# A change to a kernel

A Trainium2 kernel in raw Bass. Each change is traced through the code before it is run; then its result is given, and at the end why.

## The kernel

This version passes the check below. Parts that the changes do not touch are left out, as marked.

~~~python
from contextlib import ExitStack
import concourse.bass as bass
from concourse import mybir
ALU = mybir.AluOpType
ACT = mybir.ActivationFunctionType
F32 = mybir.dt.float32
F32R = mybir.dt.float32r
I32 = mybir.dt.int32
# ... lines 9 to 16 stand in the diff
    even = parts // 16 * 16
    eng.dma_start(out[0:even], in_[0:even]).then_inc(sem, 16)
    eng.dma_start(out[even:parts], in_[even:parts]).then_inc(sem, 16)
# ... lines 20 to 26 left out
def gps_layer(nc, x, src, dst, gnn_w, attn_l, attn_r, wq, wkv, wproj, bproj,
              gate_w, gate_b, w1, b1, w2, b2, out):
    N, D = x.shape
    H, DH = attn_l.shape
    E, _, F = w1.shape
    QH = 8
    QD = D // QH
    KC = D // P
    T, J = 125, 4
    TS = T * J
    NS = N // TS
    assert NS * TS == N and NS % 2 == 1
    CAP = -(-5 * N // (4 * E))
    T3 = 124
    TS3 = T3 * J
    ST = -(-CAP // TS3)
    ROWS = ST * TS3
    NF = F // P
    HW = DH + E
# ... lines 46 to 56 stand in the diff
    def ps_in(stack, name, shape):
        return stack.enter_context(nc.psum_tensor(name, shape, F32))
    def sem_in(stack, name):
        return stack.enter_context(nc.semaphore(name))
    def tok(t, s, w):
        return t[bass.ds(s * TS, TS), :].rearrange("(p j) w -> p j w", j=J)
# ... lines 63 to 67 left out
    with base:
        def sb(name, shape, dt=F32):
            return sb_in(base, name, shape, dt)
        ident = sb("ident", [P, P])
        mhalf = sb("mhalf", [P, J])
        x_sb = sb("x_sb", [T, 2, J, D])
        wv_t = sb("wv_t", [P, KC, D])
        wp_t = sb("wp_t", [P, KC, MW])
# ... lines 76 to 81 stand in the diff
        late = ExitStack()
        q_all = sb_in(late, "q_all", [P, KC, N])
        with ExitStack() as ph, nc.Block() as block:
            def sb1(name, shape, dt=F32):
                return sb_in(ph, name, shape, dt)
# ... lines 87 to 96 left out
            wx_f = sb1("wx_f", [P, KC, XW])
            wx_hi = sb1("wx_hi", [P, KC, XW], F32R)
            wx_lo = sb1("wx_lo", [P, KC, XW], F32R)
            wq_hi = sb1("wq_hi", [P, KC, D], F32R)
# ... lines 101 to 107 stand in the diff
            xn = sb1("xn", [T, J, D])
            xn_hi = sb1("xn_hi", [T, 2, J, GW], F32R)
            xn_lo = sb1("xn_lo", [T, 2, J, GW], F32R)
            xt_hi = sb1("xt_hi", [P, KC, TS], F32R)
# ... lines 112 to 132 left out
            s_const1 = sem_in(ph, "s_const1")
# ... lines 134 to 141 stand in the diff
            s_x_in1 = sem_in(ph, "s_x_in1")
            s_stats = sem_in(ph, "s_stats")
# ... lines 144 to 170 left out
            def _(sp):
                def load_x(s, par):
                    split_dma(sp, x_sb[:, par, :, :], tok(x, s, D), T, x_in[par])
# ... lines 174 to 182 left out
                def step(s, par, h, last, load):
# ... lines 184 to 188 left out
                    sp.dma_start(tok(table_l, s, H), tab_sb[:, par, :, TW:TW + H]).then_inc(tab_out[par], 16)
# ... lines 190 to 194 left out
                step(NS - 3, 0, (NS - 3) // 2, False, True)
                step(NS - 2, 1, 0, False, False)
# ... lines 197 to 203 stand in the diff
                pool.wait_ge(s_ident0, 1)
                nc.gpsimd.affine_select(out=ident[:, :], in_=ident[:, :], compare_op=ALU.not_equal, fill=1.0,
# ... lines 206 to 220 stand in the diff
                    passed(pool, s_pool_passed)
                    nc.gpsimd.tensor_scalar(rstd[:, :], mv[:, :, 1], EPS, None, ALU.add).then_inc(s_var_ready, 1)
                    pool.wait_ge(s_var_ready, s + 1)
# ... lines 224 to 237 stand in the diff
                    act.wait_ge(s_xn_ready, s + 1)
                    act.activation(xn_hi[:, par, :, 0:D], xn[:, :, :], ACT.Copy).then_inc(s_xnhi_ready, 1)
# ... lines 240 to 246 left out
                act.activation(wg_t, psG[1][:, :].rearrange("p (c o) -> p c o", c=KC), ACT.Copy).then_inc(s_wgt, 1)
                act.wait_ge(s_wa, 4)
                act.wait_ge(s_prep, 6)
                act.activation(wx_hi[:, :, :], wx_f[:, :, :], ACT.Copy).then_inc(s_wsplit, 1)
                def step(s, par, h, last):
                    act.wait_ge(s_t_done, s + 1)
                    for c in range(KC):
                        act.activation(xt_hi[:, c, :], psT[c][:, 0:TS], ACT.Copy).then_inc(s_hit_done, 1)
# ... lines 255 to 279 left out
            def _(dve):
# ... lines 281 to 341 left out
                for n in range(2):
# ... lines 343 to 346 left out
                    nc.vector.tensor_reduce(wx_f[:, :, H * HW + n * H:H * HW + (n + 1) * H],
                                            wprod[:, :, :].rearrange("p c (h d) -> p c h d", h=H),
                                            axis=AX.X, op=ALU.add).then_inc(s_wa, 1)
# ... lines 350 to 495 left out
        with ExitStack() as ph, nc.Block() as block:
            def sb2(name, shape, dt=F32):
                return sb_in(ph, name, shape, dt)
# ... lines 499 to 516 left out
            before = sb2("before", [P, T])
# ... lines 518 to 524 stand in the diff
            gx = sb2("gx", [T, 2, J, TW])
            gl = sb2("gl", [T, 2, J, H])
            qp = sb2("qp", [P, KC, TS])
# ... lines 528 to 532 left out
            pr2 = sb2("pr2", [T, J, 2, HW])
# ... lines 534 to 540 stand in the diff
            rstd = sb2("rstdb", [T, J])
# ... lines 542 to 545 left out
            lsum = sb2("lsum", [T, J])
            wmax = sb2("wmax", [T, J])
            oh = sb2("oh", [T, J, E])
            cum = sb2("cum", [T, J + 1, E])
            pos = sb2("pos", [T, J, E])
# ... lines 551 to 561 stand in the diff
            s_idx_in1 = sem_in(ph, "s_idx_in1")
            s_gat0 = sem_in(ph, "s_gat0")
# ... lines 564 to 571 stand in the diff
            s_dve_setup = sem_in(ph, "s_dve_setup")
# ... lines 573 to 580 left out
            s_den_max = sem_in(ph, "s_den_max")
# ... lines 582 to 588 left out
            s_stats2 = sem_in(ph, "s_stats2")
# ... lines 590 to 596 left out
            s_route = sem_in(ph, "s_route")
# ... lines 598 to 607 stand in the diff
                with eng.Fori(1, (NS - 3) // 2) as i:
                    step(2 * i, 0, i, 2)
                    step(2 * i + 1, 1, i, 2)
                step(NS - 3, 0, (NS - 3) // 2, 2)
# ... lines 612 to 614 left out
            def _(sp):
# ... lines 616 to 626 left out
                sp.dma_start(gate_bc[:, :], gate_b.rearrange("(a e) -> a e", a=1).partition_broadcast(T))\
# ... lines 628 to 634 stand in the diff
                        load(s + 2, par)
                over_steps(sp, step)
# ... lines 637 to 643 stand in the diff
                    pool.wait_ge(idx_in[par], 32 * n)
                    passed(pool, s_pool_passed)
                    for j in range(J):
                        pool.indirect_dma_start(out=gl[:, par, j, :], out_offset=None, in_=table_l,
                                                in_offset=bass.IndirectOffsetOnAxis(ap=isrc[:, par, j:j + 1], axis=0))\
                            .then_inc(gat[par], 16)
                    for j in range(J):
                        pool.indirect_dma_start(out=gx[:, par, j, :], out_offset=None, in_=table,
                                                in_offset=bass.IndirectOffsetOnAxis(ap=idst[:, par, j:j + 1], axis=0))\
                            .then_inc(gat[par], 16)
# ... lines 654 to 657 left out
                nc.gpsimd.memset(before[:, :], 1.0).then_inc(s_c_set, 1)
                pool.wait_ge(s_c_set, 1)
                for j in range(J):
                    for c in range(KC):
                        at = spread_at[:, j, c, :].rearrange("p (h d) -> p h d", d=QD)
                        nc.gpsimd.affine_select(out=at, in_=at, compare_op=ALU.not_equal, fill=1.0,
                                                base=-(j * (P // J) + c * (QH // KC)),
                                                pattern=[[-1, QH // KC], [0, QD]], channel_multiplier=1)
                nc.gpsimd.affine_select(out=before[:, :], in_=before[:, :], compare_op=ALU.is_gt, fill=0.0,
                                        base=0, pattern=[[1, T]], channel_multiplier=-1)
                nc.gpsimd.memset(ones[:, :], 1.0)
# ... lines 669 to 695 stand in the diff
                for c in range(KC):
                    act.wait_ge(s_gt_mm, KC)
                    act.activation(gt_sb[:, c, :], psB[c][:, 0:D], ACT.Copy).then_inc(s_gt_sb_done, 1)
                for c in range(KC):
                    act.wait_ge(s_mixw_mm, KC)
                    act.activation(mix_w[:, c, :], psM[:, KC + c, 0:MW], ACT.Copy).then_inc(s_mixw_set, 1)
                def att_exp(s):
                    act.wait_ge(s_att, NATT * s + 4)
                    act.activation(att2[:, :, :], att2[:, :, :], ACT.Exp).then_inc(s_att_exp, 1)
                def root(s):
                    act.wait_ge(s_aggr2, J * (s + 1))
                    act.wait_ge(s_rstd2, s)
                    act.activation(std[:, :], mv[:, :, 1], ACT.Sqrt, bias=eps2[:, :]).then_inc(s_std2, 1)
# ... lines 709 to 719 stand in the diff
            @block.vector
            def _(dve):
# ... lines 722 to 766 left out
                def att_sum(s, par):
# ... lines 768 to 774 left out
                    dve.wait_ge(s_att, NATT * s + 7)
                    nc.vector.tensor_tensor(pr[:, :, :, :],
                                            gx[:, par, :, 0:H * HW].rearrange("p j (h w) -> p j h w", h=H),
                                            wide(att2[:, :, :], HW), ALU.mult).then_inc(s_pr, 1)
                    dve.wait_ge(s_pr, NPR * s + 1)
                    nc.vector.tensor_tensor(pr2[:, :, :, :], pr[:, :, 0:2, :], pr[:, :, 2:4, :], ALU.add).then_inc(s_pr, 1)
                    dve.wait_ge(s_pr, NPR * s + 2)
                    nc.vector.tensor_tensor(pr4[:, :, :], pr2[:, :, 0, :], pr2[:, :, 1, :], ALU.add).then_inc(s_pr, 1)
                def base_of(s, par, n):
                    dve.wait_ge(s_pr, NPR * (s + 1))
                    dve.wait_ge(x_in[par], 32 * n)
                    nc.vector.tensor_tensor(xg[:, :, :].rearrange("p j (h d) -> p j h d", h=H),
                                            x_sb[:, par, :, :].rearrange("p j (h d) -> p j h d", h=H),
                                            pr4[:, :, 0:DH].rearrange("p j (a d) -> p j a d", a=1)
                                            .broadcast_to([T, J, H, DH]), ALU.add).then_inc(s_xg_done, 1)
                    nc.vector.tensor_tensor(lb[:, :, :], pr4[:, :, DH:HW],
                                            xl_all[:, bass.ds(s, 1), :, :].rearrange("p a j e -> p (a j) e"), ALU.add)\
                      .then_inc(s_lb_done, 1)
# ... lines 793 to 810 stand in the diff
                    for j in range(J):
                        nc.vector.bn_aggr(mv[:, j, :], st6[:, j, :]).then_inc(s_aggr2, 1)
                def logits(s):
                    dve.wait_ge(s_std2, s + 1)
                    nc.vector.reciprocal(rstd[:, :], std[:, :]).then_inc(s_rstd2, 1)
                    dve.wait_ge(s_rstd2, s + 1)
                    dve.wait_ge(s_lg, NLG * s + 1)
                    nc.vector.tensor_tensor(lg[:, :, :], lg[:, :, :], wide(rstd[:, :], E), ALU.mult).then_inc(s_lg, 1)
                    dve.wait_ge(s_lg, NLG * s + 2)
                    nc.vector.tensor_tensor(lg[:, :, :], lg[:, :, :], gate_bc[:, :].rearrange("p (a e) -> p a e", a=1)
                                            .broadcast_to([T, J, E]), ALU.add).then_inc(s_lg, 1)
                def choose(s):
                    dve.wait_ge(s_lg, NLG * (s + 1))
                    nc.vector.tensor_reduce(lmax[:, :], lg[:, :, :], axis=AX.X, op=ALU.max).then_inc(s_route, 1)
                    dve.wait_ge(s_route, NROUTE * s + 1)
                    nc.vector.tensor_tensor(eqm[:, :, :], lg[:, :, :], wide(lmax[:, :], E), ALU.is_equal).then_inc(s_route, 1)
                    nc.vector.tensor_tensor(lex[:, :, :], lg[:, :, :], wide(lmax[:, :], E), ALU.subtract).then_inc(s_route, 1)
                    dve.wait_ge(s_route, NROUTE * s + 2)
                    nc.vector.tensor_tensor(eqm[:, :, :], eqm[:, :, :], desc[:, :, :], ALU.mult).then_inc(s_route, 1)
                    dve.wait_ge(s_route, NROUTE * s + 4)
                    nc.vector.tensor_reduce(wmax[:, :], eqm[:, :, :], axis=AX.X, op=ALU.max).then_inc(s_route, 1)
                    dve.wait_ge(s_route, NROUTE * s + 5)
                    nc.vector.tensor_tensor(oh[:, :, :], eqm[:, :, :], wide(wmax[:, :], E), ALU.is_equal).then_inc(s_route, 1)
                    nc.vector.tensor_scalar(limit[:, :], wmax[:, :], -float(ROWS), float(E * ROWS + CAP), ALU.mult, ALU.add)\
                      .then_inc(s_route, 1)
                    for j in range(J):
                        dve.wait_ge(s_route, NROUTE * s + 6)
# ... lines 838 to 862 stand in the diff
                        den_of(s + 1)
                    logits(s)
# ... lines 865 to 873 stand in the diff
                dve.wait_ge(s_bg_mm, 1)
                nc.vector.tensor_copy(b_col[:, :, :], psD[:, 256:256 + 2 * KC].rearrange("p (c n) -> p c n", c=KC))\
# ... lines 876 to 890 left out
                nc.vector.tensor_copy(ones_r[:, :], ones[0:2, :]).then_inc(s_dve_setup, 1)
                q_scaled(0)
                att_scores(0, 0, 1)
# ... lines 894 to 899 stand in the diff
                    for fc in range(KC):
                        ins = nc.tensor.transpose(psB[c][:, fc * P:(fc + 1) * P], g_sb[:, fc, c * P:(c + 1) * P],
                                                  ident[:, :])
# ... lines 903 to 908 stand in the diff
                            ins = nc.tensor.matmul(psD[:, 0:T], ksum_at[:, c, j, :], q_all[:, c, bass.ds(s * TS + j * T, T)],
# ... lines 910 to 922 left out
                pe.wait_ge(s_den_max, 1)
# ... lines 924 to 943 left out
                def mix(s):
                    pe.wait_ge(s_qp_done, KC * (s + 1))
                    pe.wait_ge(s_x2_ready, 2 * s)
                    if not (isinstance(s, int) and s == 0):
                        pe.wait_ge(s_lg, NLG * s - 2)
                    for j in range(J):
                        nc.tensor.matmul(psM[0:T, j, 0:MW], ones_r[:, :], bias_hl[:, :], start=True, stop=False)
                        for kc in range(KC):
                            ins = nc.tensor.matmul(psM[0:T, j, 0:MW], qp[:, kc, j * T:(j + 1) * T], mix_w[:, kc, :],
# ... lines 953 to 968 stand in the diff
                        q_ksum(s + 2)
# ... lines 970 to 972 left out
                pe.wait_ge(s_dve_setup, 9)
# ... lines 974 to 979 stand in the diff
            def sb3(name, shape, dt=F32):
                return sb_in(ph, name, shape, dt)
            NG = E * ST
            wraw = sb3("wraw", [P, KC * F + NF * D])
# ... lines 984 to 986 left out
            w1_lo = sb3("w1_lo", [P, KC, F], F32R)
            w2_hi = sb3("w2_hi", [P, NF, D], F32R)
            w2_lo = sb3("w2_lo", [P, NF, D], F32R)
# ... lines 990 to 996 stand in the diff
            rstd = sb3("rstdc", [T3, J])
            nmr = sb3("nmrc", [T3, J])
            eps_c = sb3("eps_c", [P, 1])
            xn3 = sb3("xn3", [T3, J, D])
# ... lines 1001 to 1005 left out
            yb = sb3("yb", [T3, J, D])
            ys = sb3("ys", [T3, J, D])
            top = sb3("top", [T3, J, D])
            bottom = sb3("bottom", [T3, J, D])
# ... lines 1010 to 1016 stand in the diff
            s_b_in = sem_in(ph, "s_b_in")
# ... lines 1018 to 1026 left out
            s_xr_in3 = sem_in(ph, "s_xr_in3")
            s_stats = sem_in(ph, "s_stats")
# ... lines 1029 to 1043 left out
            s_limits_done = sem_in(ph, "s_limits_done")
            s_fin_done = sem_in(ph, "s_fin_done")
# ... lines 1046 to 1052 stand in the diff
            s_b1_t = sem_in(ph, "s_b1_t")
            s_b1_set = sem_in(ph, "s_b1_set")
            xr_in, sc = [s_xr_in0, s_xr_in1, s_xr_in2, s_xr_in3], [s_sc0, s_sc1]
# ... lines 1056 to 1061 left out
            def is_first(e, st):
                return isinstance(e, int) and e == 0 and st == 0
            @block.sync
            def _(sp):
                def load_w(e):
                    w1e = w1[bass.ds(e, 1), :, :].rearrange("a (c p) f -> p (a c) f", p=P)
# ... lines 1068 to 1113 stand in the diff
                    act.wait_ge(s_w_in, 32 * n)
                    act.activation(w1_hi[:, :, f * P:(f + 1) * P], w1_raw[:, :, f * P:(f + 1) * P], ACT.Copy)\
                       .then_inc(s_w1hi, 1)
                def split_w2(f, n):
                    act.wait_ge(s_w_in, 32 * n)
                    act.activation(w2_hi[:, f, :], w2_raw[:, f, :], ACT.Copy).then_inc(s_w2hi, 1)
                def root(g):
                    act.wait_ge(s_aggr, J * (g + 1))
                    act.wait_ge(s_rstd_ready, g)
                    act.activation(std[:, :], mv[:, :, 1], ACT.Sqrt, bias=eps_c[0:T3, :]).then_inc(s_std_ready, 1)
                def normal(g, slot):
# ... lines 1125 to 1131 stand in the diff
                    act.wait_ge(s_t_done, g + 1)
                    for c in range(KC):
                        act.activation(xt_hi[:, par, c, :], psX[c][:, 0:TS3], ACT.Copy).then_inc(s_hit, 1)
# ... lines 1135 to 1139 left out
                act.activation(b1_sb[:, :], psY[0][0][:, 0:E * NF], ACT.Copy).then_inc(s_b1_set, 1)
# ... lines 1141 to 1154 stand in the diff
                        g, par = ST * e + st, st % 2
                        end = last and st == ST - 1
                        for f in range(NF):
# ... lines 1158 to 1162 left out
                            act.activation(h_hi[:, f % 4, :], psH[f % 2][:, 0:TS3], ACT.Relu,
                                           bias=b1_sb[:, bass.ds(e * NF + f, 1)]).then_inc(s_hhi_ready, 1)
                            act.activation(hf[:, f % 4, :], psH[f % 2][:, 0:TS3], ACT.Relu,
                                           bias=b1_sb[:, bass.ds(e * NF + f, 1)]).then_inc(s_hf_ready, 1)
                            if is_first(e, st):
                                split_w2(f, 1)
# ... lines 1169 to 1175 stand in the diff
                                high_t(g + 1, 1 - par)
                            if st == ST - 1 and not last:
# ... lines 1178 to 1181 left out
                            if st == 0 and f < LAG and not is_first(e, 0):
                                act.wait_ge(s_w2_mm, NF * g - LAG + f + 1)
# ... lines 1184 to 1190 stand in the diff
                def split_w1(f, n):
                    dve.wait_ge(s_w1hi, NF * (n - 1) + f + 1)
                    nc.vector.tensor_tensor(w1_lo[:, :, f * P:(f + 1) * P], w1_raw[:, :, f * P:(f + 1) * P],
                                            w1_hi[:, :, f * P:(f + 1) * P].bitcast(F32), ALU.subtract).then_inc(s_w1lo, 1)
                def split_w2(f, n):
                    dve.wait_ge(s_w2hi, NF * (n - 1) + f + 1)
# ... lines 1197 to 1205 stand in the diff
                    for j in range(J):
                        nc.vector.bn_aggr(mv[:, j, :], st6[:, j, :]).then_inc(s_aggr, 1)
                def scales(g):
                    dve.wait_ge(s_std_ready, g + 1)
                    nc.vector.reciprocal(rstd[:, :], std[:, :]).then_inc(s_rstd_ready, 1)
# ... lines 1211 to 1213 left out
                def low_t(g, par):
                    for c in range(KC):
                        dve.wait_ge(s_hit, KC * g + c + 1)
                        nc.vector.tensor_tensor(xt_lo[:, par, c, :], psX[c][:, 0:TS3], xt_hi[:, par, c, :].bitcast(F32),
                                                ALU.subtract).then_inc(s_lot, 1)
# ... lines 1219 to 1231 left out
                def finite(n):
# ... lines 1233 to 1235 left out
                    dve.wait_ge(s_o_ready, n - 1)
                    nc.vector.tensor_tensor(yc[:, :, :], top[:, :, :], bottom[:, :, :], ALU.subtract).then_inc(s_yz_done, 1)
                def keep_finite(n):
                    dve.wait_ge(s_yz_done, n)
                    dve.wait_ge(s_fin_done, n)
                    passed(dve, s_dve_passed)
# ... lines 1242 to 1250 stand in the diff
                    dve.wait_ge(s_w2_mm, NF * n)
                    for pair in range(2):
                        nc.vector.tensor_tensor(yb[:, 2 * pair:2 * pair + 2, :],
                                                psY[par][pair][0:T3, :].rearrange("p (j d) -> p j d", j=2),
                                                b2_bc[:, bass.ds(e, 1), :].broadcast_to([T3, 2, D]),
                                                ALU.add).then_inc(s_yb_done, 1)
                def body(e, last):
                    for st in range(ST):
# ... lines 1259 to 1261 left out
                        for f in range(NF):
# ... lines 1263 to 1268 left out
                            nc.vector.tensor_tensor(h_lo[:, f % 4, :], hf[:, f % 4, :], h_hi[:, f % 4, :].bitcast(F32),
                                                    ALU.subtract).then_inc(s_hlo_ready, 1)
# ... lines 1271 to 1372 left out
    out = nc.dram_tensor("out_0", arrays["in_x"].shape, _mybir.dt.float32, kind="ExternalOutput").ap()
# ... lines 1374 to 1376 left out
~~~

## The check

Each version is built for the chip and then run in the instruction-level simulator with its race detector on. The run must end, and the outputs must be finite and agree with the reference within bounds. A version can fail by a data race, a semaphore race, a deadlock, NaN or inf, wrong values, a read of memory that it has not written, or a refusal by the build. The simulator fills memory that was never written with NaN and refuses most reads of bytes that still belong to an earlier tile. The race detector takes semaphore waits and drains, with what follows from them, as order. Queue order serves between TensorE's matmuls and transposes, except in the row-tile case below; on another engine it does not order a compute instruction's write after an earlier compute instruction's read, whatever the distance. It also counts as data races, when nothing orders them, two engines on one PSUM bank and 32-partition quadrant, reads included; two matmuls from different row tiles of one tiling mode into one bank and quadrant; and two Pool instructions in which different Q7 cores both read or both write the same 16 partitions, the cores being counted from each operand's start partition. A wait on an engine's compute instruction covers its earlier compute instructions. Most reads of SBUF or PSUM bytes last written under another tensor's name are refused, padding included.

## Change 1, to the kernel above

~~~diff
--- before.py
+++ after.py
@@ -9,8 +9,8 @@
 AX = mybir.AxisListType
 P = 128
 EPS = 1e-5
-FAR = 60000.0
 BIG = 1000000.0
+ROUND = 12582912.0
 def passed(eng, sem):
     eng.sem_inc(sem)
 def split_dma(eng, out, in_, parts, sem):
@@ -46,11 +46,10 @@
     TW = H * HW + H
     XW = TW + H + E
     MW = D + E
-    RW = D + 4
     GW = D + 2
     table = nc.dram_tensor("graph_table", [N, TW], F32, kind="Internal").ap()
     table_l = nc.dram_tensor("alpha_l_table", [N, H], F32, kind="Internal").ap()
-    rows = nc.dram_tensor("expert_rows", [E * ROWS, RW], F32, kind="Internal").ap()
+    NB = E * ROWS // T3
     base = ExitStack()
     def sb_in(stack, name, shape, dt=F32):
         return stack.enter_context(nc.sbuf_tensor(name, shape, dt))
@@ -76,6 +75,9 @@
         g_sb = sb("g_sb", [P, KC, GW])
         gwc = sb("gwc", [P, KC, E])
         xl_all = sb("xl_all", [T, NS, J, E])
+        from_all = sb("from_all", [T3, NB], I32)
+        to_all = sb("to_all", [T3, NB], I32)
+        prob = sb("prob", [T3, NB])
         s_pool_passed = sem_in(base, "s_pool_passed")
         s_dve_passed = sem_in(base, "s_dve_passed")
         s_act_passed = sem_in(base, "s_act_passed")
@@ -101,7 +103,6 @@
             wq_lo = sb1("wq_lo", [P, KC, D], F32R)
             wk_hi = sb1("wk_hi", [P, KC, D], F32R)
             wk_lo = sb1("wk_lo", [P, KC, D], F32R)
-            empty = sb1("empty", [P, RW])
             st6 = sb1("st6", [T, J, 6])
             mv = sb1("mv", [T, J, 2])
             rstd = sb1("rstd", [T, J])
@@ -134,8 +135,6 @@
             s_wa = sem_in(ph, "s_wa")
             s_wsplit = sem_in(ph, "s_wsplit")
             s_wsplit_lo = sem_in(ph, "s_wsplit_lo")
-            s_empty_set = sem_in(ph, "s_empty_set")
-            s_empty_out = sem_in(ph, "s_empty_out")
             s_var_ready = sem_in(ph, "s_var_ready")
             s_mhalf_set = sem_in(ph, "s_mhalf_set")
             s_x_in0 = sem_in(ph, "s_x_in0")
@@ -197,7 +196,6 @@
                 step(NS - 1, 0, 0, True, False)
                 sp.wait_ge(tab_out[0], 48 * (NS // 2 + 1))
                 sp.wait_ge(tab_out[1], 48 * (NS // 2))
-                sp.wait_ge(s_empty_out, 16 * (E * ROWS // (P * J)))
             @block.gpsimd
             def _(pool):
                 nc.gpsimd.memset(ident[:, :], 0.0).then_inc(s_ident0, 1)
@@ -206,15 +204,6 @@
                                         base=0, pattern=[[-1, P]], channel_multiplier=1).then_inc(s_ident1, 1)
                 nc.gpsimd.memset(whole, 1.0)
                 nc.gpsimd.memset(g_pair, 0.0).then_inc(s_prep_set, 1)
-                nc.gpsimd.memset(empty[:, :], 0.0).then_inc(s_empty_set, 1)
-                pool.wait_ge(s_empty_set, 1)
-                nc.gpsimd.memset(empty[:, D + 1:D + 2], FAR).then_inc(s_empty_set, 1)
-                pool.wait_ge(s_empty_set, 2)
-                groups = rows.rearrange("(g p j) w -> g p j w", p=P, j=J)
-                def clear(g):
-                    pool.dma_start(groups[bass.ds(g, 1), :, :, :].rearrange("a p j w -> (a p) j w"),
-                                   empty[:, :].rearrange("p (a w) -> p a w", a=1).broadcast_to([P, J, RW]))\
-                        .then_inc(s_empty_out, 16)
                 def rstd_of(s):
                     pool.wait_ge(s_aggr, J * (s + 1))
                     pool.wait_ge(s_xn_ready, s)
@@ -224,14 +213,9 @@
                     nc.gpsimd.tensor_tensor(rstd[:, :], rstd[:, :], mhalf[0:T, :], ALU.pow).then_inc(s_rstd_ready, 1)
                 nc.gpsimd.memset(mhalf[:, :], -0.5).then_inc(s_mhalf_set, 1)
                 pool.wait_ge(s_mhalf_set, 1)
-                for s in range(3):
+                rstd_of(0)
+                with pool.Fori(1, NS) as s:
                     rstd_of(s)
-                    clear(s)
-                with pool.Fori(3, NS) as s:
-                    rstd_of(s)
-                    clear(s)
-                with pool.Fori(NS, E * ROWS // (P * J)) as s:
-                    clear(s)
             @block.scalar
             def _(act):
                 def xn_high(s, par):
@@ -518,7 +502,6 @@
             ones = sb2("ones", [P, T])
             desc = sb2("desc", [T, J, E])
             limit = sb2("limit", [T, J])
-            token = sb2("token", [T, J])
             seen = sb2("seen", [T, E])
             isrc = sb2("isrc", [T, 2, J], I32)
             idst = sb2("idst", [T, 2, J], I32)
@@ -534,7 +517,7 @@
             pr4 = sb2("pr4", [T, J, HW])
             xg = sb2("xg", [T, J, D])
             lb = sb2("lb", [T, J, E])
-            xd = sb2("xd", [T, 2, J, RW])
+            xd = sb2("xd", [T, 2, J, D])
             st6 = sb2("st6b", [T, J, 6])
             mv = sb2("mvb", [T, J, 2])
             std = sb2("std2", [T, J])
@@ -551,11 +534,20 @@
             picked = sb2("picked", [T, J, E])
             over = sb2("over", [T, J])
             slotf = sb2("slotf", [T, J])
-            slots = sb2("slots", [T, 2, J], I32)
+            blk = sb2("block_f", [T, J])
+            row = sb2("row_f", [T, J])
+            val = sb2("val", [T, 2, J])
+            nval = sb2("nval", [T, 2, J])
+            upto = sb2("upto", [T, T3 + NB])
+            away = sb2("away", [T, J, T3 + NB])
+            at_row = sb2("at_row", [T, J, T3])
+            at_block = sb2("at_block", [T, J, 2, NB])
+            vacant = sb2("vacant", [T3, NB])
+            index_f = sb2("index_f", [T3, NB])
             psB = [ps_in(ph, f"psB{c}", [P, 512]) for c in range(KC)]
             psM = ps_in(ph, "psM", [P, J, 512])
             psD = ps_in(ph, "psD", [P, 512])
-            psC = ps_in(ph, "psC", [P, 512])
+            psP = ps_in(ph, "psP", [P, 512])
             s_x_in0 = sem_in(ph, "s_x_in0")
             s_x_in1 = sem_in(ph, "s_x_in1")
             s_idx_in0 = sem_in(ph, "s_idx_in0")
@@ -564,8 +556,6 @@
             s_gat1 = sem_in(ph, "s_gat1")
             s_x_out0 = sem_in(ph, "s_x_out0")
             s_x_out1 = sem_in(ph, "s_x_out1")
-            s_scat0 = sem_in(ph, "s_scat0")
-            s_scat1 = sem_in(ph, "s_scat1")
             s_c_zero = sem_in(ph, "s_c_zero")
             s_c_in = sem_in(ph, "s_c_in")
             s_c_set = sem_in(ph, "s_c_set")
@@ -598,10 +588,14 @@
             s_l_exp = sem_in(ph, "s_l_exp")
             s_cum_done = sem_in(ph, "s_cum_done")
             s_pos_mm = sem_in(ph, "s_pos_mm")
-            s_slots_ready = sem_in(ph, "s_slots_ready")
+            s_place = sem_in(ph, "s_place")
+            s_away = sem_in(ph, "s_away")
+            s_at_ready = sem_in(ph, "s_at_ready")
+            s_perm_mm = sem_in(ph, "s_perm_mm")
+            s_perm_set = sem_in(ph, "s_perm_set")
             x_in, idx_in = [s_x_in0, s_x_in1], [s_idx_in0, s_idx_in1]
-            gat, x_out, scat = [s_gat0, s_gat1], [s_x_out0, s_x_out1], [s_scat0, s_scat1]
-            NATT, NPR, NLG, NROUTE = 7, 3, 3, 12
+            gat, x_out = [s_gat0, s_gat1], [s_x_out0, s_x_out1]
+            NATT, NPR, NLG, NROUTE, NPLACE, NAWAY = 7, 3, 3, 11, 7, 9
             def over_steps(eng, step):
                 step(0, 0, 0, 2)
                 step(1, 1, 0, 2)
@@ -628,7 +622,7 @@
                   .then_inc(s_c_in, 16)
                 def step(s, par, h, ahead):
                     sp.wait_ge(s_x2_ready, 2 * (s + 1))
-                    split_dma(sp, tok(out, s, D), xd[:, par, :, 0:D], T, x_out[par])
+                    split_dma(sp, tok(out, s, D), xd[:, par, :, :], T, x_out[par])
                     if ahead == 2:
                         sp.wait_ge(s_xg_done, s + 1)
                         sp.wait_ge(gat[par], 32 * J * (h + 1))
@@ -637,7 +631,6 @@
                 for par in range(2):
                     n = NS // 2 + (1 - par)
                     sp.wait_ge(x_out[par], 32 * n)
-                    sp.wait_ge(scat[par], 16 * J * n)
             @block.gpsimd
             def _(pool):
                 def gather(s, par, n):
@@ -669,27 +662,22 @@
                 nc.gpsimd.memset(eps2[:, :], EPS)
                 nc.gpsimd.iota(desc[:, :, :], [[0, J], [-1, E]], base=E, channel_multiplier=0,
                                allow_small_or_imprecise_dtypes=True)
-                nc.gpsimd.iota(token[:, :], [[1, J]], base=0, channel_multiplier=J,
+                nc.gpsimd.iota(val[:, 0, :], [[1, J]], base=1 - TS, channel_multiplier=J,
                                allow_small_or_imprecise_dtypes=True)
-                nc.gpsimd.memset(xd[:, :, :, :], 0.0)
+                nc.gpsimd.iota(upto[:, 0:T3], [[1, T3]], base=0, channel_multiplier=0,
+                               allow_small_or_imprecise_dtypes=True)
+                nc.gpsimd.iota(upto[:, T3:T3 + NB], [[1, NB]], base=0, channel_multiplier=0,
+                               allow_small_or_imprecise_dtypes=True)
                 nc.gpsimd.memset(cum[:, 0, :], 0.0)
                 nc.gpsimd.memset(seen[:, :], 0.0).then_inc(s_c_set, 1)
                 pool.wait_ge(s_c_set, 2)
                 nc.gpsimd.iota(seen[0:1, :], [[ROWS, E]], base=0, channel_multiplier=0,
                                allow_small_or_imprecise_dtypes=True).then_inc(s_c_set, 1)
                 gather(1, 1, 1)
-                def scatter(s, par):
-                    pool.wait_ge(s_slots_ready, s + 1)
-                    passed(pool, s_pool_passed)
-                    for j in range(J):
-                        pool.indirect_dma_start(out=rows, in_=xd[:, par, j, :], in_offset=None,
-                                                out_offset=bass.IndirectOffsetOnAxis(ap=slots[:, par, j:j + 1], axis=0),
-                                                bounds_check=E * ROWS - 1, oob_is_err=False).then_inc(scat[par], 16)
                 def step(s, par, h, ahead):
                     if ahead == 2:
                         pool.wait_ge(s_pr, NPR * s + 1)
                         gather(s + 2, par, h + 2)
-                    scatter(s, par)
                 over_steps(pool, step)
             @block.scalar
             def _(act):
@@ -709,11 +697,32 @@
                 def logit_exp(s):
                     act.wait_ge(s_route, NROUTE * s + 3)
                     act.activation(lex[:, :, :], lex[:, :, :], ACT.Exp).then_inc(s_l_exp, 1)
+                def one_hots(s):
+                    act.wait_ge(s_place, NPLACE * (s + 1))
+                    act.wait_ge(s_perm_mm, s)
+                    act.wait_ge(s_at_ready, 3 * J * s)
+                    act.activation(nval[:, :, :], val[:, :, :], ACT.Copy, scale=-1.0).then_inc(s_away, 1)
+                    passed(act, s_act_passed)
+                    for j in range(J):
+                        act.activation(away[:, j, 0:T3], upto[:, 0:T3], ACT.Abs, bias=row[:, j:j + 1], scale=-1.0)\
+                           .then_inc(s_away, 1)
+                    for j in range(J):
+                        act.activation(away[:, j, T3:T3 + NB], upto[:, T3:T3 + NB], ACT.Abs, bias=blk[:, j:j + 1],
+                                       scale=-1.0).then_inc(s_away, 1)
+                    act.wait_ge(s_away, NAWAY * (s + 1))
+                    passed(act, s_act_passed)
+                    for j in range(J):
+                        act.activation(at_row[:, j, :], away[:, j, 0:T3], ACT.Relu, bias=1.0, scale=-1.0)\
+                           .then_inc(s_at_ready, 1)
+                        for n in range(2):
+                            act.activation(at_block[:, j, n, :], away[:, j, T3:T3 + NB], ACT.Relu, bias=val[:, n, j:j + 1],
+                                           scale=nval[:, n, j:j + 1]).then_inc(s_at_ready, 1)
                 def step(s, par, h, ahead):
                     root(s)
                     logit_exp(s)
                     if ahead > 0:
                         att_exp(s + 1)
+                    one_hots(s)
                 act.wait_ge(s_c_set, 2)
                 att_exp(0)
                 over_steps(act, step)
@@ -793,18 +802,15 @@
                 def rows_of(s, par, h):
                     dve.wait_ge(s_xg_done, s + 1)
                     dve.wait_ge(x_out[par], 32 * h)
-                    dve.wait_ge(scat[par], 16 * J * h)
                     for n in range(2):
                         dve.wait_ge(s_mix_mm, 2 * s + n + 1)
-                        nc.vector.tensor_tensor(xd[:, par, 2 * n:2 * n + 2, 0:D], psM[0:T, 2 * n:2 * n + 2, 0:D],
+                        nc.vector.tensor_tensor(xd[:, par, 2 * n:2 * n + 2, :], psM[0:T, 2 * n:2 * n + 2, 0:D],
                                                 xg[:, 2 * n:2 * n + 2, :], ALU.add).then_inc(s_x2_ready, 1)
                     dve.wait_ge(s_lb_done, s + 1)
                     nc.vector.tensor_tensor(lg[:, :, :], psM[0:T, :, D:MW], lb[:, :, :], ALU.add).then_inc(s_lg, 1)
-                    nc.vector.tensor_scalar(xd[:, par, :, D + 1], token[:, :], 0.0, None, ALU.add)
                     for j in range(J):
                         dve.wait_ge(s_x2_ready, 2 * s + j // 2 + 1)
-                        nc.vector.bn_stats(st6[:, j, :], xd[:, par, j, 0:D]).then_inc(s_stats2, 1)
-                    nc.vector.tensor_scalar(token[:, :], token[:, :], float(TS), None, ALU.add)
+                        nc.vector.bn_stats(st6[:, j, :], xd[:, par, j, :]).then_inc(s_stats2, 1)
                     dve.wait_ge(s_stats2, J * (s + 1))
                     dve.wait_ge(s_std2, s)
                     passed(dve, s_dve_passed)
@@ -838,25 +844,35 @@
                         dve.wait_ge(s_cum_done, J * s + j)
                         nc.vector.tensor_tensor(cum[:, j + 1, :], cum[:, j, :], oh[:, j, :], ALU.add)\
                           .then_inc(s_cum_done, 1)
-                def place(s, par):
+                def place(s):
                     dve.wait_ge(s_l_exp, s + 1)
                     nc.vector.tensor_reduce(lsum[:, :], lex[:, :, :], axis=AX.X, op=ALU.add).then_inc(s_route, 1)
                     dve.wait_ge(s_pos_mm, s + 1)
                     nc.vector.tensor_tensor(pos[:, :, :], cum[:, 0:J, :],
-                                            psC[0:T, 0:E].rearrange("p (a e) -> p a e", a=1).broadcast_to([T, J, E]),
+                                            psD[0:T, 128:128 + E].rearrange("p (a e) -> p a e", a=1).broadcast_to([T, J, E]),
                                             ALU.add).then_inc(s_route, 1)
                     nc.vector.tensor_tensor(seen[:, :], seen[:, :], cum[:, J, :], ALU.add)
                     dve.wait_ge(s_route, NROUTE * s + 9)
                     nc.vector.tensor_tensor(picked[:, :, :], pos[:, :, :], oh[:, :, :], ALU.mult).then_inc(s_route, 1)
-                    dve.wait_ge(s_route, NROUTE * s + 8)
-                    nc.vector.reciprocal(xd[:, par, :, D], lsum[:, :])
                     dve.wait_ge(s_route, NROUTE * s + 10)
                     nc.vector.tensor_reduce(slotf[:, :], picked[:, :, :], axis=AX.X, op=ALU.add).then_inc(s_route, 1)
+                    dve.wait_ge(s_at_ready, 3 * J * s)
+                    nc.vector.tensor_scalar(val[:, 0, :], val[:, 0, :], float(TS), None, ALU.add).then_inc(s_place, 1)
+                    dve.wait_ge(s_route, NROUTE * s + 8)
+                    nc.vector.reciprocal(val[:, 1, :], lsum[:, :]).then_inc(s_place, 1)
                     dve.wait_ge(s_route, NROUTE * s + 11)
-                    nc.vector.tensor_tensor(over[:, :], slotf[:, :], limit[:, :], ALU.is_ge).then_inc(s_route, 1)
-                    dve.wait_ge(s_route, NROUTE * s + 12)
-                    nc.vector.scalar_tensor_tensor(slots[:, par, :], over[:, :], BIG, slotf[:, :], ALU.mult, ALU.add)\
-                      .then_inc(s_slots_ready, 1)
+                    nc.vector.tensor_tensor(over[:, :], slotf[:, :], limit[:, :], ALU.is_ge).then_inc(s_place, 1)
+                    dve.wait_ge(s_place, NPLACE * s + 3)
+                    nc.vector.scalar_tensor_tensor(slotf[:, :], over[:, :], BIG, slotf[:, :], ALU.mult, ALU.add)\
+                      .then_inc(s_place, 1)
+                    dve.wait_ge(s_place, NPLACE * s + 4)
+                    nc.vector.tensor_scalar(blk[:, :], slotf[:, :], 1.0 / T3, 0.5 / T3 - 0.5, ALU.mult, ALU.add)\
+                      .then_inc(s_place, 1)
+                    dve.wait_ge(s_place, NPLACE * s + 5)
+                    nc.vector.tensor_scalar(blk[:, :], blk[:, :], ROUND, ROUND, ALU.add, ALU.subtract).then_inc(s_place, 1)
+                    dve.wait_ge(s_place, NPLACE * s + 6)
+                    nc.vector.scalar_tensor_tensor(row[:, :], blk[:, :], -float(T3), slotf[:, :], ALU.mult, ALU.add)\
+                      .then_inc(s_place, 1)
                 def step(s, par, h, ahead):
                     rows_of(s, par, h)
                     if ahead > 0:
@@ -865,9 +881,10 @@
                     choose(s)
                     if ahead > 0:
                         q_scaled(s + 1)
-                    place(s, par)
                     if ahead > 0:
                         att_scores(s + 1, 1 - par, h + par + 1)
+                    place(s)
+                    if ahead > 0:
                         att_sum(s + 1, 1 - par)
                         base_of(s + 1, 1 - par, h + par + 1)
                 den_of(0)
@@ -894,6 +911,14 @@
                 att_sum(0, 0)
                 base_of(0, 0, 1)
                 over_steps(dve, step)
+                dve.wait_ge(s_perm_mm, NS)
+                nc.vector.tensor_scalar(index_f[:, :], psP[0:T3, 0:NB], -1.0, 0.0, ALU.add, ALU.max).then_inc(s_perm_set, 1)
+                nc.vector.tensor_scalar(vacant[:, :], psP[0:T3, 0:NB], 0.0, BIG, ALU.is_equal, ALU.mult)\
+                  .then_inc(s_perm_set, 1)
+                nc.vector.tensor_copy(prob[:, :], psP[0:T3, NB:2 * NB])
+                dve.wait_ge(s_perm_set, 2)
+                nc.vector.tensor_copy(from_all[:, :], index_f[:, :])
+                nc.vector.tensor_tensor(to_all[:, :], index_f[:, :], vacant[:, :], ALU.add)
             @block.tensor
             def _(pe):
                 for c in range(KC):
@@ -903,6 +928,8 @@
                     ins.then_inc(s_gt_mm, 1)
                 def q_ksum(s):
                     pe.wait_ge(s_den_max, s)
+                    if not (isinstance(s, int) and s < 2):
+                        pe.wait_ge(s_route, NROUTE * (s - 2) + 9)
                     n = 0
                     for j in range(J):
                         for c in range(KC):
@@ -953,16 +980,26 @@
                                                    start=False, stop=kc == KC - 1)
                         if j % 2:
                             ins.then_inc(s_mix_mm, 1)
-                def positions(s):
+                def positions(s, ahead):
                     pe.wait_ge(s_cum_done, J * (s + 1))
                     pe.wait_ge(s_route, NROUTE * s)
-                    nc.tensor.matmul(psC[0:T, 0:E], before[0:T, :], cum[:, J, :], start=True, stop=False)
-                    nc.tensor.matmul(psC[0:T, 0:E], ones[0:T, :], seen[:, :], start=False, stop=True)\
+                    pe.wait_ge(s_den_max, s + 2 if ahead > 0 else NS)
+                    nc.tensor.matmul(psD[0:T, 128:128 + E], before[0:T, :], cum[:, J, :], start=True, stop=False)
+                    nc.tensor.matmul(psD[0:T, 128:128 + E], ones[0:T, :], seen[:, :], start=False, stop=True)\
                       .then_inc(s_pos_mm, 1)
+                def listed(s, last):
+                    pe.wait_ge(s_at_ready, 3 * J * (s + 1))
+                    for j in range(J):
+                        ins = nc.tensor.matmul(psP[0:T3, 0:2 * NB], at_row[:, j, :],
+                                               at_block[:, j, :, :].rearrange("p n b -> p (n b)"),
+                                               start=isinstance(s, int) and s == 0 and j == 0, stop=last and j == J - 1)
+                    ins.then_inc(s_perm_mm, 1)
                 def step(s, par, h, ahead):
+                    if not (isinstance(s, int) and s == 0):
+                        listed(s - 1, False)
                     if ahead > 0:
                         den_spread(s + 1)
-                    positions(s)
+                    positions(s, ahead)
                     if ahead > 0:
                         mix(s + 1)
                     if ahead > 1:
@@ -974,6 +1011,7 @@
                 q_ksum(1)
                 mix(0)
                 over_steps(pe, step)
+                listed(NS - 1, True)
         late.close()
         late.close()
         with ExitStack() as ph, nc.Block() as block:
@@ -990,7 +1028,7 @@
             b1_rows = sb3("b1_rows", [E * NF, P])
             b1_sb = sb3("b1_sb", [P, E * NF])
             b2_bc = sb3("b2_bc", [T3, E, D])
-            xr = sb3("xr", [T3, ST, J, RW])
+            xr = sb3("xr", [T3, ST, J, D])
             st6 = sb3("st6c", [T3, J, 6])
             mv = sb3("mvc", [T3, J, 2])
             std = sb3("std", [T3, J])
@@ -1010,7 +1048,8 @@
             yc = sb3("yc", [T3, J, D])
             fin = sb3("fin", [T3, J, D], I32)
             o_sb = sb3("o_sb", [T3, 2, J, D])
-            tok_i = sb3("tok_i", [T3, 2, J], I32)
+            from_i = sb3("from_i", [T3, ST, J], I32)
+            to_i = sb3("to_i", [T3, 2, J], I32)
             psX = [ps_in(ph, f"psX3{c}", [P, 512]) for c in range(KC)]
             psH = [ps_in(ph, f"psH{c}", [P, 512]) for c in range(2)]
             psY = [[ps_in(ph, f"psY{p}{c}", [P, 512]) for c in range(J // 2)] for p in range(2)]
@@ -1046,7 +1085,8 @@
             s_yz_done = sem_in(ph, "s_yz_done")
             s_yp_done = sem_in(ph, "s_yp_done")
             s_o_ready = sem_in(ph, "s_o_ready")
-            s_tok_ready = sem_in(ph, "s_tok_ready")
+            s_from = sem_in(ph, "s_from")
+            s_to = sem_in(ph, "s_to")
             s_sc0 = sem_in(ph, "s_sc0")
             s_sc1 = sem_in(ph, "s_sc1")
             s_eps_set = sem_in(ph, "s_eps_set")
@@ -1068,46 +1108,51 @@
                     w2e = w2[bass.ds(e, 1), :, :].rearrange("a (c p) d -> p (a c) d", p=P)
                     sp.dma_start(w1_raw, w1e).then_inc(s_w_in, 16)
                     sp.dma_start(w2_raw, w2e).then_inc(s_w_in, 16)
-                def load_x(g, slot):
-                    split_dma(sp, xr[:, slot, :, :], rows[bass.ds(g * TS3, TS3), :].rearrange("(p j) w -> p j w", j=J),
-                              T3, xr_in[slot])
-                load_x(0, 0)
                 sp.dma_start(b1_rows[:, :], b1.rearrange("e (c p) -> (e c) p", p=P)).then_inc(s_b_in, 16)
                 load_w(0)
                 sp.dma_start(b2_bc[:, :, :], b2.rearrange("(a e) d -> a (e d)", a=1).partition_broadcast(T3)
                              ).then_inc(s_b2_in, 16)
-                for g in range(1, ST):
-                    load_x(g, g)
                 def body(e, last):
                     for st in range(ST):
-                        g = ST * e + st
                         if st == 1 and not last:
                             for sem in (s_w1hi, s_w1lo, s_w2hi, s_w2lo):
                                 sp.wait_ge(sem, NF * (e + 1))
                             load_w(e + 1)
-                        if not is_first(e, st) and not (last and st > 0):
-                            sp.wait_ge(s_o_ready, g)
-                            sp.wait_ge(s_tok_ready, g)
-                            load_x(g + ST - 1, (st - 1) % ST)
                 over_experts(sp, body)
                 sp.wait_ge(sc[0], 16 * J * (NG // 2))
                 sp.wait_ge(sc[1], 16 * J * (NG // 2))
             @block.gpsimd
             def _(pool):
-                def scatter(n, par):
+                def gather(g, slot):
+                    if not isinstance(g, int) or g >= ST:
+                        pool.wait_ge(s_o_ready, g - ST + 1)
+                    nc.gpsimd.tensor_copy(from_i[:, slot, :], from_all[:, bass.ds(J * g, J)]).then_inc(s_from, 1)
+                    pool.wait_ge(s_from, g + 1)
+                    passed(pool, s_pool_passed)
+                    for j in range(J):
+                        pool.indirect_dma_start(out=xr[:, slot, j, :], out_offset=None, in_=out,
+                                                in_offset=bass.IndirectOffsetOnAxis(ap=from_i[:, slot, j:j + 1], axis=0))\
+                            .then_inc(xr_in[slot], 16)
+                def scatter(n, par, used):
+                    pool.wait_ge(sc[par], 16 * J * used)
+                    nc.gpsimd.tensor_copy(to_i[:, par, :], to_all[:, bass.ds(J * (n - 1), J)]).then_inc(s_to, 1)
+                    pool.wait_ge(s_to, n)
                     pool.wait_ge(s_o_ready, n)
-                    pool.wait_ge(s_tok_ready, n)
                     passed(pool, s_pool_passed)
                     for j in range(J):
                         pool.indirect_dma_start(out=out, in_=o_sb[:, par, j, :], in_offset=None,
-                                                out_offset=bass.IndirectOffsetOnAxis(ap=tok_i[:, par, j:j + 1], axis=0),
+                                                out_offset=bass.IndirectOffsetOnAxis(ap=to_i[:, par, j:j + 1], axis=0),
                                                 bounds_check=N - 1, oob_is_err=False).then_inc(sc[par], 16)
+                for g in range(ST):
+                    gather(g, g)
                 def body(e, last):
                     for st in range(ST):
                         if not is_first(e, st):
-                            scatter(ST * e + st, 1 - st % 2)
+                            scatter(ST * e + st, 1 - st % 2, e * (ST // 2) + (st - 1) // 2)
+                            if not (last and st > 0):
+                                gather(ST * e + st + ST - 1, (st - 1) % ST)
                 over_experts(pool, body)
-                scatter(NG, 1)
+                scatter(NG, 1, NG // 2 - 1)
             @block.scalar
             def _(act):
                 def split_w1(f, n):
@@ -1125,7 +1170,7 @@
                     act.wait_ge(s_nmr_ready, g + 1)
                     act.wait_ge(s_t_done, g)
                     for j in range(J):
-                        ins = act.activation(xn3[:, j, :], xr[:, slot, j, 0:D], ACT.Identity, bias=nmr[:, j:j + 1],
+                        ins = act.activation(xn3[:, j, :], xr[:, slot, j, :], ACT.Identity, bias=nmr[:, j:j + 1],
                                              scale=rstd[:, j:j + 1])
                     ins.then_inc(s_xn_ready, 1)
                 def high_t(g, par):
@@ -1141,14 +1186,14 @@
                 act.wait_ge(s_b1_set, 1)
                 for f in range(NF):
                     split_w1(f, 1)
-                def times_prob(n, slot, pair):
+                def times_prob(n, pair):
                     if pair == 0:
                         act.wait_ge(s_yp_done, n - 1)
                         act.wait_ge(s_limits_done, 2 * (n - 1))
                         act.wait_ge(s_fin_done, n - 1)
                     act.wait_ge(s_yb_done, 2 * (n - 1) + pair + 1)
                     for j in range(2 * pair, 2 * pair + 2):
-                        ins = act.activation(ys[:, j, :], yb[:, j, :], ACT.Copy, scale=xr[:, slot, j, D:D + 1])
+                        ins = act.activation(ys[:, j, :], yb[:, j, :], ACT.Copy, scale=prob[:, bass.ds(J * (n - 1) + j, 1)])
                     ins.then_inc(s_ys_done, 1)
                 def body(e, last):
                     for st in range(ST):
@@ -1169,7 +1214,7 @@
                             if f == 1 and not end:
                                 root(g + 1)
                             if f in (2, 3) and not is_first(e, st):
-                                times_prob(g, (st - 1) % ST, f - 2)
+                                times_prob(g, f - 2)
                             if f == 4 and not end:
                                 normal(g + 1, (st + 1) % ST)
                             if f == 6 and not end:
@@ -1184,7 +1229,7 @@
                                 split_w2(NF - LAG + f, e + 1)
                 over_experts(act, body)
                 for pair in range(2):
-                    times_prob(NG, ST - 1, pair)
+                    times_prob(NG, pair)
             @block.vector
             def _(dve):
                 nc.vector.memset(eps_c[:, :], EPS).then_inc(s_eps_set, 1)
@@ -1197,9 +1242,9 @@
                     nc.vector.tensor_tensor(w2_lo[:, f, :], w2_raw[:, f, :], w2_hi[:, f, :].bitcast(F32),
                                             ALU.subtract).then_inc(s_w2lo, 1)
                 def stats(g, slot, n):
-                    dve.wait_ge(xr_in[slot], 32 * n)
-                    for j in range(J):
-                        nc.vector.bn_stats(st6[:, j, :], xr[:, slot, j, 0:D]).then_inc(s_stats, 1)
+                    dve.wait_ge(xr_in[slot], 16 * J * n)
+                    for j in range(J):
+                        nc.vector.bn_stats(st6[:, j, :], xr[:, slot, j, :]).then_inc(s_stats, 1)
                     dve.wait_ge(s_xn_ready, g)
                     dve.wait_ge(s_stats, J * (g + 1))
                     passed(dve, s_dve_passed)
@@ -1242,9 +1287,8 @@
                     nc.vector.copy_predicated(yc[:, :, :], fin[:, :, :], ys[:, :, :]).then_inc(s_yp_done, 1)
                 def sums(n, par, slot, used):
                     dve.wait_ge(sc[par], 16 * J * used)
-                    nc.vector.tensor_copy(tok_i[:, par, :], xr[:, slot, :, D + 1]).then_inc(s_tok_ready, 1)
                     dve.wait_ge(s_yp_done, n)
-                    nc.vector.tensor_tensor(o_sb[:, par, :, :], yc[:, :, :], xr[:, slot, :, 0:D], ALU.add)\
+                    nc.vector.tensor_tensor(o_sb[:, par, :, :], yc[:, :, :], xr[:, slot, :, :], ALU.add)\
                       .then_inc(s_o_ready, 1)
                 def with_bias(n, par, e):
                     dve.wait_ge(s_ys_done, 2 * (n - 1))
~~~

### Trace

1. Hunks in order.
- Constants: `FAR` goes and `ROUND` = 12582912 comes; `RW` and DRAM `rows` go; `NB = E * ROWS // T3`.
- Base: `from_all`, `to_all`, `prob`, each [124, NB].
- Phase A: `empty`, `clear`, `s_empty_set`, `s_empty_out` and the final wait go; Pool's loop runs only `rstd_of`.
- Phase B buffers: `token` and `slots` go; `blk`, `row`, `val`, `nval`, `upto`, `away`, `at_row`, `at_block`, `vacant`, `index_f` come; `xd` narrows to D; bank `psC` becomes `psP`.
- Phase B semaphores: `scat` and `s_slots_ready` go; `s_place`, `s_away`, `s_at_ready`, `s_perm_mm`, `s_perm_set` come; `NROUTE` 12 to 11.
- ACT gains `one_hots`; DVE's `place` is rewritten and moved behind `att_scores`; a DVE tail builds the index lists.
- PE: positions move to `psD[0:T, 128:128 + E]`; `listed` accumulates into `psP`.
- Phase C: SP's `load_x` becomes Pool `gather` from `out`; `tok_i` becomes `to_i`; `prob` supplies the scale.

2. Removed waits. `s_empty_out`, `scat` and `s_tok_ready` lose both their increments and their waits. Pool's `rstd_of(0)` and `Fori(1, NS)` still make NS trips, so `s_rstd_ready` keeps its total.

3. Do the route counts still match? In `choose`: lmax 1, eqm 2, lex 3, eqm 4, wmax 5, oh 6, limit 7. In `place`: lsum 8, pos 9, picked 10, slotf 11. That is 11. `s_place`: val 1, reciprocal 2, over 3, slotf 4, blk 5, blk 6, row 7, so `NPLACE` 7 holds. `s_away`: 1 + 4 + 4 = 9.

4. Slot arithmetic. For slot 124k the value before rounding is k - 0.496, which gives k; for 124k + 123 it is k + 0.496, which gives k again. `row` is then 0 to 123. An overflowed slot has about 1e6 added, so its block is above 8000 and no `at_block` column matches. `relu(val - val*away)` is val at distance 0, 0 at distance 1 and clipped beyond. `val` starts at token + 1 - 500 and gains 500 before each use, so s=0 holds token + 1. The values are right.

5. Reuse across steps. `place(s)` waits `s_at_ready, 3 * J * s` before touching `val`, `blk` or `row`, so ACT's reads for s-1 are over. ACT waits the same count before rewriting `nval` and `away`, and `s_perm_mm, s` before rewriting `at_row` and `at_block`. `listed(0)` runs in step 1 with an int, so only that matmul has `start=True`; the loop passes expressions and never starts again. `psP` is its own tensor, so no other group's start clears its bits. The Pool iotas into `upto` and `val` precede the second `s_c_set`, for which ACT waits.

6. `psD` is shared between the den columns 0:125 and the positions at 128. Can DVE read while PE writes? `positions(s)` waits `s_den_max` ≥ s+2, or NS on the last step. `q_ksum(s)` waits `s_route` ≥ 11(s-2)+9, which is the DVE read of the positions. The rest of `den_of` and `den_spread` is left out. In the printed lines both directions have a wait.

7. Does that ring close into a deadlock? At step s, DVE runs `den_of(s+1)`, logits, choose, `q_scaled(s+1)`, `att_scores(s+1)`, `place(s)`. PE runs `listed(s-1)`, `den_spread(s+1)`, `positions(s)`, `mix(s+1)`, `q_ksum(s+2)`. `listed(s-1)` needs ACT's `one_hots(s-1)`, which needs `place(s-1)` from the previous DVE step and `listed(s-2)`. ACT does `att_exp(s+1)` before `one_hots(s)`, and DVE does `att_scores(s+1)` before `place(s)`. The dependencies point backwards; no cycle appears.

8. Space in PSUM: the old `groups` view needs E*ROWS divisible by 512, so E*ST is a multiple of 32 and NB a multiple of 128. `psP` needs 2*NB ≤ 512, which holds for E*ST of 32 or 64. N is not printed. `bias=1.0` is an immediate, and the Trainium skill's ScalarE page allows immediates.

9. Phase C counts. With ST=4, `scatter(1, 0, 0)` at e=0, st=1; `scatter(4, 1, 1)` at e=1, st=0, since 2 + (-1)//2 is 1, and scatter 2 was the one earlier use of par 1; the last is `scatter(NG, 1, NG//2-1)`. `to_i` is thus free. `gather` waits `s_o_ready, g - ST + 1` before reusing `from_i` and `xr`; each gather adds 64 to `xr_in`, matching `16 * J * n`. Group g takes blocks 4g to 4g+3 for source, target and `prob` alike.

10. The new DRAM pairing is that `gather` reads `out` while `scatter` writes `out`. Before, loads came from `rows`. Are the touched rows disjoint? Occupied slots hold distinct tokens, so a real token's row is read by its own gather, whose completion reaches its own scatter through `stats` and `sums`. Vacant slots differ: `index_f` is `max(psP - 1, 0)`, so 0 - 1 becomes 0, and every vacant slot reads `out[0]`. On the target side a vacant slot gets `BIG` and is dropped by the bounds check. Token 0 is a live row, since it is the first of its expert and sits under capacity.

11. Trace with ST=4 and token 0 in expert 0. Token 0 has slot 0, in group 0. Pool issues gathers 0, 1, 2, 3 at the start. Group 3 covers slots 1488 to 1983, mostly beyond a usual expert's share and in part beyond CAP unless CAP equals ROWS, so it has vacant slots that read `out[0]`. At step st=1 Pool issues `scatter(1, 0, 0)`, which writes `out[0]`. Its waits are `sc[0]` ≥ 0, `s_to` ≥ 1 and `s_o_ready` ≥ 1. The last follows group 0's data, and `stats` of groups 1 and 2 at most. Group 3's `xr_in[3]` is awaited only in `stats` of group 3, steps later. For another expert e0, gather 4·e0+3 is issued at step 4·e0 and scatter 4·e0+1 follows in the next step, the same picture.

12. Does the Pool queue order them? The Trainium skill's DMA page says nothing orders DMAs across the 16 engines and that the completion semaphore is the author's only order; the check likewise denies order to a write after an earlier read. With ST=2 the pair is scatter(n) and the gather of group n+2 one step on: that gather waits `s_o_ready` n+1, and `sc` of scatter n is awaited only in scatter n+2. No wait on `sc` closes it there, unless token 0 falls in the last expert.

13. Would values show it? The vacant row's result has `prob` 0 and an out-of-range target, so whichever `out[0]` is read changes no output. Only the ordering is at fault. The older scatters into `out` also overlap one another unordered, but on distinct rows, so a detector working on the actual rows lets those pass and sees this pair.

14. Weighing: counts, lists, banks and slot reuse hold in the printed lines. The one fault is the clamp to row 0, which makes vacant gathers read a row of `out` that a scatter writes with no wait between them. The forecast is a data race in phase C. The doubt is whether the detector resolves the rows of an indirect DMA; if it does not, the outputs should agree.

Verdict before the run: it fails with a data race (chance of passing: 40 in 100).

### Result

The version failed with a data race.

~~~text
RaceCondition: Single-core race (core 0)
WRITE(out_0) without proper synchronization with prior op READ(out_0) that updates s_xr_in3 to 192, but this WRITE only waited on s_xr_in3 >= 128. Both are SDMA packets (numbered per (queue, engine) ring, over the whole run, in the order their producers registered them): prior is packet #279 on SWDGE queue 0 (qPoolDynamic) engine 7; current is packet #280 on SWDGE queue 0 (qPoolDynamic) engine 8: different SDMA engines of one queue, and nothing but a waited semaphore orders packets across engines. Remedy: wait the earlier DMA's semaphore before issuing the later one, or keep every packet of on [cut]
Prior Instruction I-3926 :  PL DMACopy out=[dt.float32@xr_set+3840:[[4096, 124], [1, 256]]] in=[dt.float32@out_0_set:[[256, 12500], [1, 256]], dt.int32@from_i_set+15:[[16, 124], [1, 1]], R[Pool_last_index_3924]] queue=qPoolDynamic mode=Copy oob_is_err=True cce_op=AluOpType.bypass single_packet=False ant_dge_precooked=False  update:S[s_xr_in3]+=16
Current Instruction I-3944 :  PL DMACopy out=[dt.float32@out_0_set:[[256, 12500], [1, 256]]] in=[dt.float32@o_sb_set:[[2048, 124], [1, 256]], dt.int32@to_i_set:[[8, 124], [1, 1]], R[Pool_val_12499_3942]] queue=qPoolDynamic mode=Copy oob_is_err=False cce_op=AluOpType.bypass single_packet=False ant_dge_precooked=False  update:S[s_sc0]+=16
~~~

## Trying a fix

Step 11 found this fault. `s_xr_in3` at 192 marks `gather(11, 3)`, group 4·2+3; the write on `s_sc0` is `scatter(9, 0, 4)`, which saw only 128. The repair must order gathers before scatters and, for step 12's reverse pair, scatters before gathers: Pool waits after each.

~~~diff
--- before.py
+++ after.py
@@ -1124,5 +1124,5 @@
             @block.gpsimd
             def _(pool):
-                def gather(g, slot):
+                def gather(g, slot, n):
                     if not isinstance(g, int) or g >= ST:
                         pool.wait_ge(s_o_ready, g - ST + 1)
@@ -1134,4 +1134,5 @@
                                                 in_offset=bass.IndirectOffsetOnAxis(ap=from_i[:, slot, j:j + 1], axis=0))\
                             .then_inc(xr_in[slot], 16)
+                    pool.wait_ge(xr_in[slot], 16 * J * n)
                 def scatter(n, par, used):
                     pool.wait_ge(sc[par], 16 * J * used)
@@ -1144,6 +1145,7 @@
                                                 out_offset=bass.IndirectOffsetOnAxis(ap=to_i[:, par, j:j + 1], axis=0),
                                                 bounds_check=N - 1, oob_is_err=False).then_inc(sc[par], 16)
+                    pool.wait_ge(sc[par], 16 * J * (used + 1))
                 for g in range(ST):
-                    gather(g, g)
+                    gather(g, g, 1)
                 def body(e, last):
                     for st in range(ST):
@@ -1151,5 +1153,5 @@
                             scatter(ST * e + st, 1 - st % 2, e * (ST // 2) + (st - 1) // 2)
                             if not (last and st > 0):
-                                gather(ST * e + st + ST - 1, (st - 1) % ST)
+                                gather(ST * e + st + ST - 1, (st - 1) % ST, e + 1 + (st + ST - 1) // ST)
                 over_experts(pool, body)
                 scatter(NG, 1, NG // 2 - 1)
~~~

Every gather's reads of `out` end before Pool issues the next scatter, and every scatter's writes end before the next gather. Gather 11 waits 64·3 = 192 and scatter 9 waits 64·5 = 320, matching the increments. The waits concern only DMAs already issued, so they add no cycle. What remains is a fault this race hid, such as wrong values or a race late in phase C; the traced counts make that the smaller risk. Chance of passing: 87 in 100.

The patched version passed the check.

The pass confirms that the completion waits close the reported race, with counts that end in no deadlock (the patched version was not run on a chip). The missing order is supplied, but more of it than needed: the waits stand even where no vacant row is read. That the repair "must" also order scatters before gathers was not shown: the message reports only a gather before a scatter, and step 12's reverse pair was traced for ST=2, while the strides in the message give ST=4. Overlap between gathers and scatters in flight is given up, and vacant slots still read `out[0]`. No wait was tested alone.

## Why change 1 failed

The deciding rule is the message's, and the Trainium skill's DMA page agrees: only a waited semaphore orders packets across engines. Before the change, loads read the separate `rows` tensor, which no scatter in phase C wrote.

On a chip (not run) the order is also absent, but the row read, old or new, is finite, belongs to a vacant slot, has `prob` 0 and is dropped on scatter. Outputs would be unharmed.

The trace in hindsight. Steps 10 and 11 decided it, with e0 = 2 in place of the traced expert 0.

False: step 12, "`sc` of scatter n is awaited only in scatter n+2". `sums` also has `dve.wait_ge(sc[par], 16 * J * used)`, and SP waits both at the end. At ST=2 neither orders the pair of step 12. At ST=4 the pair is ordered, by Pool's own wait in scatter 4·e0+3 and by the wait in `sums` as well: the gather of the next expert's last group comes after that scatter on Pool and waits `s_o_ready` up to 4·e0+4, which comes after `sums` of 4·e0+3 has waited for scatter 4·e0+1, if `used` counts as in `scatter` (the calls of `sums` are left out).

Also too wide: step 12, "the check likewise denies order to a write after an earlier read". That sentence of the check is about the queues of the compute engines. Within one ring a later packet's write does come after an earlier packet's read; the reported packets are on different DMA engines, so the finding on the gather before the scatter stands.

Step 6 rested partly on left-out `den_of` and `den_spread`, step 7 on left-out `att_scores`. Step 14's doubt is settled by the failing run: `scatter(1, 0, 0)` follows the gather of group 3 with the same gap, yet the race was reported only at expert 2, so the detector evidently resolves rows. The patched version orders both kinds of pair.

To carry over. When a gather and a scatter are moved onto one DRAM tensor, follow the index given to unused slots: a clamp to row 0 makes a padding read collide with a live row's write unless a completion wait stands between them.
